# A change to a kernel

A Trainium2 kernel in raw Bass. Each change is traced through the code before it is run; then its result is given, and at the end why.

## The inputs

From the reference program:

~~~python
kernel_name = 'mk_xattn_ffn_d4_seqx_r4_7d67ff'
~~~

The reference program's inputs, by name, type and shape:

~~~text
x: float32 [8, 256, 256]
ctx_1024: float32 [8, 256, 256]
mask_BxS2_bk0: bool [8, 256]
L0_xattn_rms_scale: float32 [256]
L0_xattn_q_w: float32 [4, 256, 64]
L0_xattn_kv_w: float32 [2, 1, 256, 64]
L0_xattn_out_w: float32 [4, 64, 256]
L0_ffn_Wg: float32 [256, 8]
L0_ffn_W1: float32 [8, 256, 512]
L0_ffn_b1: float32 [8, 512]
L0_ffn_W2: float32 [8, 512, 256]
L0_ffn_b2: float32 [8, 256]
L1_xattn_Wq: float32 [256, 256]
L1_xattn_bq: float32 [256]
L1_xattn_Wk: float32 [256, 256]
L1_xattn_bk: float32 [256]
L1_xattn_Wv: float32 [256, 256]
L1_xattn_bv: float32 [256]
L1_xattn_Wo: float32 [256, 256]
L1_xattn_bo: float32 [256]
L1_ffn_gate_W: float32 [256, 8]
L1_ffn_gate_b: float32 [8]
L1_ffn_W1: float32 [8, 256, 512]
L1_ffn_b1: float32 [8, 512]
L1_ffn_W2: float32 [8, 512, 256]
L1_ffn_b2: float32 [8, 256]
L1_ffn_ln_gamma: float32 [256]
L1_ffn_ln_beta: float32 [256]
L2_xattn_ig_kernel: float32 [768, 4]
L2_xattn_ig_bias: float32 [4]
L2_xattn_fg_kernel: float32 [768, 4]
L2_xattn_fg_bias: float32 [4]
L2_xattn_outnorm_weight: float32 [4, 64]
L2_ffn_W_r: float32 [256, 256]
L2_ffn_W_k: float32 [256, 256]
L2_ffn_W_v: float32 [256, 256]
L2_ffn_mu_r: float32 [256]
L2_ffn_mu_k: float32 [256]
L3_xattn_Wq: float32 [256, 256]
L3_xattn_bq: float32 [256]
L3_xattn_Wk: float32 [256, 256]
L3_xattn_bk: float32 [256]
L3_xattn_Wv: float32 [256, 256]
L3_xattn_bv: float32 [256]
L3_xattn_Wo: float32 [256, 256]
L3_xattn_bo: float32 [256]
L3_ffn_router_w: float32 [8, 256]
L3_ffn_router_b: float32 [8]
L3_ffn_W: float32 [8, 256, 512]
L3_ffn_V: float32 [8, 256, 512]
L3_ffn_W_out: float32 [8, 512, 256]
~~~

## The kernel

This version passes the check below. Parts that the changes do not touch are left out, as marked.

~~~python
from contextlib import ExitStack
import numpy as np
import concourse.bass as bass
from concourse import mybir
F32 = mybir.dt.float32
BF16 = mybir.dt.bfloat16
I32 = mybir.dt.int32
U32 = mybir.dt.uint32
U8 = mybir.dt.uint8
ALU = mybir.AluOpType
ACT = mybir.ActivationFunctionType
AX = mybir.AxisListType
P = 128
B, S, D = 8, 256, 256
TPB = S // P
NT = B * TPB
DC = D // P
LN_EPS = 1e-5
E, H = 8, 512
HC = H // P
R = 128
# ... lines 22 to 37 left out
    for sem in sems:
# ... lines 39 to 45 left out
    def sem(n):
        made.append(nc.alloc_semaphore(name + n))
        return made[-1]
# ... lines 49 to 85 left out
    def __init__(self, eng, sem, base=0):
        self.eng, self.sem, self.base, self.n = eng, sem, base, 0
# ... lines 88 to 96 left out
def after(eng, sem, count):
    if count > 0:
        eng.wait_ge(sem, count)
def mha_block(nc, G, ctx, sems, took, layer, ctx_t, rt, incoming=None):
# ... lines 101 to 105 left out
    X, PS, name = G.X, G.PS, layer + "_"
    w, vec, w_landed = G.weights["w_" + layer], G.weights["v_" + layer], G.landed[layer]
    sb = lambda n, shape, dt=F32: ctx.enter_context(nc.sbuf_tensor(name + n, shape, dt))
    sem = lambda n: sems(name + n)
# ... lines 110 to 136 left out
    bo_added, added = sem("bo_added"), sem("added")
# ... lines 138 to 150 left out
    def gpsimd_program(pool):
        pool.wait_ge(w_landed, 16 * 2)
        for b in range(B + 3):
# ... lines 154 to 156 left out
            if b < B:
                pair = slice(TPB * b, TPB * (b + 1))
                pool.wait_ge(var_ready, b + 1)
                pool.tensor_tensor(rstd[:, pair], var_eps[:, pair], G.mhalf(TPB), ALU.pow).then_inc(rstd_ready, 1)
                pool.wait_ge(rstd_ready, b + 1)
                after(pool, xT_done, b)
                for i in range(TPB):
                    t = TPB * b + i
                    ins = pool.tensor_scalar(xn[:, i, :], X[:, t, :], moments[:, t, 0:1], rstd[:, t:t + 1],
                                             ALU.subtract, ALU.mult)
                ins.then_inc(xn_ready, 1)
                pool.wait_ge(xn_ready, b + 1)
                x = X[:, TPB * b:TPB * (b + 1), :]
                pool.tensor_tensor(x, x, bo.unsqueeze(1).to_broadcast([P, TPB, D]), ALU.add).then_inc(bo_added, 1)
# ... lines 171 to 234 left out
    def vector_program(vector):
        arrived = [0]
        def arrive(b, part):
            tiles, pair = (TPB * b, TPB * b + 1), slice(TPB * b, TPB * (b + 1))
            after(vector, arrived_s, arrived[0])
            if part < 2:
                if not incoming:
                    return
                if part == 0:
                    vector.wait_ge(incoming.landed[b % 2], 16 * (b // 2 + 1))
                for i, t in enumerate(tiles):
                    ins = vector.scalar_tensor_tensor(out=X[:, t, :], in0=incoming.ring[:, b % 2, i, part, :],
                                                      scalar=incoming.share[:, part, t:t + 1], in1=X[:, t, :],
                                                      op0=ALU.mult, op1=ALU.add)
                if part:
                    ins.then_inc(summed, 1)
                    vector.wait_ge(summed, b + 1)
                    return
            elif part == 2:
                for t in tiles:
                    ins = vector.bn_stats(stats[:, t, :], X[:, t, :])
            elif part == 3:
                for t in tiles:
                    ins = vector.bn_aggr(moments[:, t, :], stats[:, t, :])
            else:
                vector.tensor_scalar(var_eps[:, pair], moments[:, pair, 1], LN_EPS, None, ALU.add).then_inc(var_ready, 1)
                return
            ins.then_inc(arrived_s, 1)
            arrived[0] += 1
        for part in range(5):
            arrive(0, part)
        vector.memset(nmax[:, :, :, :], 0.0).then_inc(zeros_ready, 1)
        vector.memset(vaug[:, :, :, :, :], 1.0).then_inc(ones_ready, 1)
        for part in range(5):
            arrive(1, part)
# ... lines 270 to 280 left out
        def maximum(n):
# ... lines 282 to 286 left out
            vector.tensor_reduce(nmax[:, p, :, at], ps_s[n % 2][:, :].rearrange("p (k s) -> p k s", s=S),
                                 AX.X, ALU.min).then_inc(max_ready, 1)
# ... lines 289 to 303 left out
        def add(b):
            vector.wait_ge(out_done, b + 1)
            vector.wait_ge(bo_added, b + 1)
            x = X[:, TPB * b:TPB * (b + 1), :]
            vector.tensor_tensor(x, ps_q[:, :].rearrange("p (k d) -> p k d", d=D), x, ALU.add).then_inc(added, 1)
        rt.begin(vector)
        values(0)
        for u in range(LAST + PAIRS):
            b, s = divmod(u, PAIRS)
            if s == 0 and b >= 2:
                vector.wait_ge(added, b - 1)
                rt.moments_of(vector, b - 2)
# ... lines 316 to 321 left out
            if b + 2 < B and 1 <= s <= 5:
                arrive(b + 2, s - 1)
# ... lines 324 to 335 left out
        vector.wait_ge(added, B)
    def tensor_program(pe):
# ... lines 338 to 359 left out
        def project_q(b):
            pe.wait_ge(xnT_ready, b + 1)
            if b:
                after(pe, added, b - 2)
# ... lines 364 to 377 left out
        def scores(u):
# ... lines 379 to 388 left out
            for part in range(TPB):
                at = slice(part * P, (part + 1) * P)
# ... lines 391 to 448 left out
        def count_chosen(b):
            pe.wait_ge(k_ready, min(b + 5, B))
            after(pe, added, b + 2)
# ... lines 452 to 456 left out
        def route(b):
            pe.wait_ge(v_ready, min(b + 4, B))
            after(pe, added, b + 1)
# ... lines 460 to 500 left out
TOKENS = B * S
# ... lines 502 to 504 left out
class Dispatch:
    def __init__(self, nc, G, ctx, sems, name, layer, joint, capacity=None):
        sb = lambda n, shape, dt=F32: ctx.enter_context(nc.sbuf_tensor(name + n, shape, dt))
        sem = lambda n: sems(name + n)
        self.G, self.joint, self.capacity = G, joint, capacity
# ... lines 510 to 512 left out
        self.stats, self.moments = sb("stats", [P, NT, 6]), sb("moments", [P, NT, 2])
        self.var_eps, self.rstd = sb("var_eps", [P, NT]), sb("rstd", [P, NT])
        self.xT = sb("xT", [P, 2, DC, S])
        self.logits, self.best = sb("logits", [P, 2, TPB, E]), sb("best", [P, NT, 8])
        self.best_at = sb("best_at", [P, NT, 8], U32)
        self.expert = sb("expert", [P, NT, 2])
        self.chosen = sb("chosen", [P, 2, TPB, 3, E], BF16)
        self.before, self.ones = sb("before", [P, P], BF16), sb("ones", [P, P], BF16)
        self.rank = sb("rank", [P, TPB, self.W, E])
        self.picked = sb("picked", [P, TPB, 2, E])
        self.src = sb("src", [P, NT, ROW])
        self.running = sb("running", [P, self.W, E])
        self.slot = sb("slot", [P, NT, 2])
        self.slots = sb("slots", [P, NT, 2], U32)
# ... lines 527 to 547 left out
        vector.tensor_copy(self.before[:, :], self.G.const("before"))
# ... lines 549 to 552 left out
    def moments_of(self, vector, b):
        for t in (TPB * b, TPB * b + 1):
            ins = vector.bn_stats(self.stats[:, t, :], self.G.X[:, t, :])
        self.chain(vector, ins)
        for t in (TPB * b, TPB * b + 1):
            ins = vector.bn_aggr(self.moments[:, t, :], self.stats[:, t, :])
        self.chain(vector, ins)
        pair = slice(TPB * b, TPB * (b + 1))
        vector.tensor_scalar(self.var_eps[:, pair], self.moments[:, pair, 1], LN_EPS, None,
                             ALU.add).then_inc(self.moments_ready, 1)
    def root(self, pool, b):
        pair = slice(TPB * b, TPB * (b + 1))
        pool.wait_ge(self.moments_ready, b + 1)
        pool.tensor_tensor(self.rstd[:, pair], self.var_eps[:, pair], self.G.mhalf(TPB), ALU.pow).then_inc(self.rstd_ready, 1)
    def normalize(self, eng, b):
        eng.wait_ge(self.rstd_ready, b + 1)
        for t in (TPB * b, TPB * b + 1):
            ins = eng.tensor_scalar(self.src[:, t, 0:D], self.G.X[:, t, :], self.moments[:, t, 0:1],
                                       self.rstd[:, t:t + 1], ALU.subtract, ALU.mult)
        ins.then_inc(self.xn_ready, 1)
# ... lines 573 to 600 left out
    def choose(self, vector, b):
        pair, q = slice(TPB * b, TPB * (b + 1)), b % 2
        vector.wait_ge(self.logits_done, b + 1)
        after(vector, self.counted, b - 1)
        vector.tensor_tensor(self.logits[:, q, :, :], self.small(b, "logits").rearrange("p (t e) -> p t e", e=E),
                             self.bias[:, :].unsqueeze(1).to_broadcast([P, TPB, E]), ALU.add).then_inc(self.logits_read, 1)
# ... lines 607 to 610 left out
        if not self.joint:
            best = self.best[:, pair, :]
            vector.tensor_tensor(self.weight[:, q, :, :], best, best[:, :, 0:1].to_broadcast([P, TPB, E]),
                                 ALU.subtract).then_inc(self.shifted, 1)
# ... lines 615 to 617 left out
        self.chain(vector, vector.tensor_copy(self.expert[:, pair, :], self.best_at[:, pair, 0:2]))
        self.chain(vector, vector.tensor_tensor(self.chosen[:, q, :, 0:2, :],
                                                self.G.const("iota").unsqueeze(1).unsqueeze(1).to_broadcast([P, TPB, 2, E]),
                                                self.expert[:, pair, :].unsqueeze(3).to_broadcast([P, TPB, 2, E]), ALU.is_equal))
# ... lines 622 to 627 left out
    def count(self, pe, b):
        which = slice(2, 3) if self.joint else slice(0, 2)
        of = lambda t: self.chosen[:, b % 2, t, which, :].rearrange("p k e -> p (k e)")
        n = self.W * E
        rank, total = self.small(b, "rank"), self.small(b, "total")
        before, ones = self.before[:, :], self.ones[:, :]
        pe.wait_ge(self.chosen_ready, b + 1)
        after(pe, self.placed, b)
        pe.matmul(rank[:, 0:n], before, of(0), start=True, stop=True)
        pe.matmul(rank[:, n:2 * n], before, of(1), start=True, stop=False)
        pe.matmul(rank[:, n:2 * n], ones, of(0), start=False, stop=True)
        pe.matmul(total, ones, of(0), start=True, stop=False)
        pe.matmul(total, ones, of(1), start=False, stop=True).then_inc(self.counted, 1)
    def place(self, vector, b):
        pair, q = slice(TPB * b, TPB * (b + 1)), b % 2
        flat = lambda t: t.rearrange("p w e -> p (w e)")
        vector.wait_ge(self.counted, b + 1)
        self.chain(vector, vector.tensor_tensor(self.rank[:, :, :, :].rearrange("p t w e -> p t (w e)"),
                                                self.small(b, "rank").rearrange("p (t n) -> p t n", t=TPB),
                                                flat(self.running[:, :, :]).unsqueeze(1).to_broadcast([P, TPB, self.W * E]),
# ... lines 648 to 651 left out
        if self.joint:
            rank = rank.to_broadcast([P, TPB, 2, E])
        self.chain(vector, vector.tensor_tensor(self.picked[:, :, :, :], self.chosen[:, q, :, 0:2, :], rank, ALU.mult))
        self.chain(vector, vector.tensor_reduce(self.slot[:, pair, :], self.picked[:, :, :, :], AX.X, ALU.add))
        if self.joint:
            vector.tensor_copy(self.src[:, pair, TO:TO + 1], self.expert[:, pair, 0:1])
        else:
            second = self.slot[:, pair, 1:2]
            vector.tensor_scalar(self.src[:, pair, TO:TO + 1], second, 2.0, 1.0, ALU.mult, ALU.add)
            self.chain(vector, vector.tensor_scalar(second, second, 2.0, None, ALU.mult))
            vector.wait_ge(self.weighed, b + 1)
            self.chain(vector, vector.tensor_reduce(self.total[:, :], self.weight[:, q, :, :], AX.X, ALU.add))
            self.chain(vector, vector.reciprocal(self.total[:, :], self.total[:, :]))
            vector.tensor_tensor(self.src[:, pair, SHARE:SHARE + 2], self.weight[:, q, :, 0:2], bcast(self.total[:, :], 2), ALU.mult)
        vector.tensor_copy(self.slots[:, pair, :], self.slot[:, pair, :]).then_inc(self.placed, 1)
# ... lines 667 to 674 left out
    def all_scattered(self):
        return 16 * NT * 2
# ... lines 677 to 679 left out
    def bound(self, vector):
        chain = lambda ins: self.chain(vector, ins)
        region = self.G.const("region").unsqueeze(1).to_broadcast([P, self.W, E])
# ... lines 683 to 685 left out
        chain(vector.tensor_tensor(tiles, self.running[:, :, :], region, ALU.subtract))
# ... lines 687 to 696 left out
        chain(vector.tensor_tensor(first, first, tiles, ALU.subtract))
        chain(vector.scalar_tensor_tensor(out=tiles, in0=region, scalar=1.0 / R, in1=first, op0=ALU.mult, op1=ALU.subtract))
# ... lines 699 to 712 left out
def moe_block(nc, G, ctx, sems, took, name, rt, weights, biases, capacity=None, over_all=True, affine=None, out_rows=None, leaving=None):
    GLU, BOOST = biases is None, affine is not None
# ... lines 715 to 717 left out
    X, PS = G.X, G.PS
    sb = lambda m, shape, dt=F32: ctx.enter_context(nc.sbuf_tensor(name + m, shape, dt))
    sem = lambda n: sems(name + n)
# ... lines 721 to 723 left out
    xt, xT = sb("xt", [P, LATER if BOOST else ROW]), sb("xT", [P, DC, R])
    hT, gate = sb("hT", [P, HC, R]), sb("gate", [P, HC, R]) if GLU else None
    y, z, y2 = sb("y", [P, 2, ROW]), sb("z", [P, 2, D]), sb("y2", [P, D])
    half, base = sb("half", [P, P]), sb("base", [P, 2, D])
# ... lines 728 to 743 stand in the diff
    width = [ROW, LATER]
    pads = [[sb(f"pad{p}{k}", [P, width[p]]) for k in range(2)] for p in range(len(passes))]
    zeroed = sem("zeroed")
# ... lines 747 to 754 left out
        return lambda j: rt.rows(p)[bass.ds(((j + start).with_bounds(min_val=0, max_val=E * CAP_TILES - 1)) * R, R), :]
    def all_stored(eng, at, count):
        pairs = (count + 1) >> 1
# ... lines 758 to 768 stand in the diff
                t = step - behind
                if not 0 <= t < NT:
                    continue
                if k == 0:
                    vector.wait_ge(took_landed[t], 16)
                else:
# ... lines 775 to 812 stand in the diff
        if biases is not None:
# ... lines 814 to 820 stand in the diff
        for p, at in enumerate(passes):
            prime(sync, at.x_landed)
            first = rows_of(sync, p, 0)
# ... lines 824 to 835 left out
            sync.wait_ge(at.xT_ready, PRIMED + count)
            sync.dma_start(xt[:, 0:width[p]], rt.rows(p)[0:R, :]).then_inc(at.x_landed, 16)
            all_stored(sync, at, count)
# ... lines 839 to 848 stand in the diff
            for b in range(B):
                pair = slice(TPB * b, TPB * (b + 1))
                sync.wait_ge(added[1], TPB * (b + 1))
                sync.dma_start(out_rows[:, pair, :], X[:, pair, :]).then_inc(out_stored, 16)
            sync.wait_ge(out_stored, 16 * B)
        sync.wait_ge(passes[-1].x_landed, PRIMED + 16 * count + 16)
        sync.sem_inc(went_on, 1)
    def gpsimd_program(pool):
        for p, at in enumerate(passes):
            for i, k in enumerate((0, 1, 1)):
                at_row = 2 * TOKENS + (3 + 3 * p + i) * R
                pool.dma_start(G.yout[at_row:at_row + R, :], X[:, 0, :]).then_inc(at.stored[k], 16)
# ... lines 861 to 866 left out
        if BOOST:
            rt.pad(pool, 1, pads[1], range(E))
        for p, at in enumerate(passes):
            away, width = (G.rows[1], ROW) if BOOST and p == 0 else (G.yout, D)
            count = pool.value_load(rt.bounds[0:1, p, 0, E - 1:E], min_val=1, max_val=TILES)
            if p:
# ... lines 873 to 880 stand in the diff
                    pool.sem_inc(went_on, 1)
                    if k:
                        pool.wait_ge(at.stored[1], 32 + 16 * j)
# ... lines 884 to 897 stand in the diff
            eng.dma_start(up[q][i][:, :, :], weights[i][e].rearrange("(c p) n -> p c n", p=P)).then_inc(weights_landed[q], 16)
        eng.dma_start(down[q][:, :, :], weights[UP][e].rearrange("(c p) n -> p c n", p=P)).then_inc(weights_landed[q], 16)
    def scalar_program(act):
        rt.turned(act, B - 1)
        if BOOST:
# ... lines 903 to 905 left out
        if not BOOST:
# ... lines 907 to 911 left out
        for p, at in enumerate(passes):
# ... lines 913 to 916 left out
            def expert(e, lo, hi):
                n = E * p + e
                if n + WB - 1 < E * len(passes):
                    if e:
                        act.wait_ge(at.y_done, PRIMED + lo)
                    elif p:
# ... lines 923 to 936 left out
    def vector_program(vector):
        def lay_pads():
            lo, _ = CONST["pads"]
            trash, none, beside = (G.consts[:, lo + k:lo + k + 1] for k in range(3))
            tiles = [pad for of in pads for pad in of]
# ... lines 942 to 945 left out
            for p in range(len(passes)):
                for k in range(2):
                    vector.tensor_scalar(pads[p][k][:, TOK:TOK + 1], trash, float(R * k), None, ALU.add)
                    if BOOST and p == 0:
# ... lines 950 to 952 left out
        rt.moments_of(vector, B - 1)
        rt.place(vector, B - 2)
        rt.normalize(vector, B - 1)
# ... lines 956 to 960 left out
        if BOOST:
            shares(vector.memset(y[:, :, D:ROW], 0.0))
            shares(vector.tensor_scalar(half[:, :], G.const("ident"), 0.5, None, ALU.mult))
        if not BOOST:
            vector.tensor_tensor(weight[:, :, :], rt.best[:, :, :], rt.best[:, :, 0:1].to_broadcast([P, NT, 8]),
                                 ALU.subtract).then_inc(shifted, 1)
# ... lines 967 to 970 left out
        def share_out():
            vector.wait_ge(weight_ready, 1)
            shares(vector.tensor_reduce(total[:, :], weight[:, :, :] if over_all else weight[:, :, 0:2], AX.X, ALU.add))
# ... lines 974 to 983 left out
        for p, at in enumerate(passes):
# ... lines 985 to 1005 left out
            if not BOOST:
                share_out()
            def expert(e, lo, hi):
                with vector.Fori(lo, hi) as j:
# ... lines 1010 to 1035 left out
                    if not BOOST:
# ... lines 1037 to 1043 left out
                    elif p:
# ... lines 1045 to 1048 left out
                                                    in1=base[:, bass.ds(j % 2, 1), :].rearrange("p o d -> p (o d)"),
                                                    op0=ALU.mult, op1=ALU.add).then_inc(at.y_ready, 1)
                    else:
                        vector.tensor_tensor(out_to(y), ps_y[:, 0:D], b2[:, e, :], ALU.add).then_inc(at.y_ready, 1)
# ... lines 1053 to 1061 stand in the diff
        rt.count(pe, B - 2)
        keep_busy(pe, G, PS[7], 6)
        rt.turn(pe, B - 1)
# ... lines 1065 to 1109 left out
def shared(nc, ctx, name):
    sems = semaphores(nc, ctx, name)
    return sems, ctx.enter_context(nc.sbuf_tensor(name + "took", [P, NT, 2, D], F32))
class Handed:
    def __init__(self, nc, G, ctx, sems):
        self.yout = G.yout
        self.ring = ctx.enter_context(nc.sbuf_tensor("ring", [P, 2, TPB, 2, D], F32))
        self.share = ctx.enter_context(nc.sbuf_tensor("ring_share", [P, 2, NT], F32))
        self.landed = [sems(f"ring{r}_landed") for r in range(2)]
    def load(self, eng, b):
        rows = self.yout[2 * S * b:2 * S * (b + 1), :].rearrange("(i p k) d -> p i (k d)", i=TPB, k=2)
# ... lines 1121 to 1126 left out
def l0(nc, G, a, handed):
    with ExitStack() as ctx:
        sems, took = shared(nc, ctx, "l0_")
        rt = Dispatch(nc, G, ctx, sems, "r0_", "route0", True)
        attend = l0_attention(nc, G, ctx, sems, took, a, rt)
        experts = moe_block(nc, G, ctx, sems, took, "f0_", rt, (a["W1_0"], a["W2_0"]), (a["b1_0"], a["b2_0"]), leaving=handed)
        in_one_block(nc, G.PS, rt, attend, experts)
def l1(nc, G, a, handed):
    with ExitStack() as ctx:
        sems, took = shared(nc, ctx, "l1_")
        rt = Dispatch(nc, G, ctx, sems, "r1_", "route1", False)
        attend = mha_block(nc, G, ctx, sems, took, "mha1", a["ctxT"], rt, handed)
        experts = moe_block(nc, G, ctx, sems, took, "f1_", rt, (a["W1_1"], a["W2_1"]), (a["b1_1"], a["b2_1"]), affine=a["affine1"])
        in_one_block(nc, G.PS, rt, attend, experts)
def l3(nc, G, a):
    with ExitStack() as ctx:
        sems, took = shared(nc, ctx, "l3_")
        rt = Dispatch(nc, G, ctx, sems, "r3_", "route3", True, CAPACITY)
        attend = mha_block(nc, G, ctx, sems, took, "mha3", a["ctxT"], rt)
        experts = moe_block(nc, G, ctx, sems, took, "f3_", rt, (a["W_3"], a["V_3"], a["Wout_3"]), None, capacity=CAPACITY,
# ... lines 1147 to 1149 left out
def l0_attention(nc, G, ctx, sems, took, a, rt):
    HEADS, DH, HALF = 4, 64, 32
    RMS_EPS = 1e-6
    X, PS, name = G.X, G.PS, "a0_"
    sb = lambda n, shape, dt=F32: ctx.enter_context(nc.sbuf_tensor(name + n, shape, dt))
    sem = lambda n: sems(name + n)
    w, wk, wv, gain = (G.weights[n] for n in ("w_att0", "wk_att0", "wv_att0", "gain_att0"))
    context = sb("context", [P, NT, D])
    mask, fill = sb("mask", [P, B, S], U8), sb("fill", [P, B, S], BF16)
    kept = took[:, 8:12, :, :].rearrange("p a i s -> p (a i) s")
    share = sb("share", [P, P], BF16)
    stats, moments = sb("stats", [P, NT, 6]), sb("moments", [P, NT, 2])
    c_stats, c_moments = sb("c_stats", [P, NT, 6]), sb("c_moments", [P, NT, 2])
    square = sb("square", [P, TPB])
    squares, factors = sb("squares", [P, B, 2 * TPB]), sb("factors", [P, B, 2 * TPB])
    xn, cn, xnT, cnT = (took[:, at, :, :] for at in range(12, 16))
# ... lines 1166 to 1169 left out
    prob, probT = took[:, 0:HEADS, :, :], took[:, HEADS:2 * HEADS, :, :]
    encT = sb("encT", [P, DC, S])
    x_in, c_in = [sem(f"x{b}_in") for b in range(B)], [sem(f"c{b}_in") for b in range(B)]
# ... lines 1173 to 1180 left out
    scaled, p_done, copied, pv_done = sem("scaled"), sem("p_done"), sem("copied"), sem("pv_done")
    encT_ready, out_done, added = sem("encT_ready"), sem("out_done"), sem("added")
    ps_x, ps_k, ps_o, ps_p, ps_s = PS[0], PS[1], PS[2], PS[3], PS[4:8]
    def sync_program(sync):
        def load(b, c):
            pair = slice(TPB * b, TPB * (b + 1))
            sync.dma_start(X[:, pair, :], G.x_rows[:, pair, :]).then_inc(x_in[b], 16)
            if c:
                sync.dma_start(context[:, pair, :], G.ctx_rows[:, pair, :]).then_inc(c_in[b], 16)
# ... lines 1190 to 1200 left out
    def gpsimd_program(pool):
        def roots(b):
            pool.wait_ge(squares_ready, b + 1)
            pool.tensor_tensor(factors[:, b, :], squares[:, b, :], G.mhalf(2 * TPB), ALU.pow).then_inc(factors_ready, 1)
# ... lines 1205 to 1207 left out
        for w_ in range(B + 1):
            if w_ + 2 < B:
                roots(w_ + 2)
            if 0 < w_ < B:
                rt.root(pool, w_ - 1)
                rt.normalize(pool, w_ - 1)
            if w_ >= 3:
                rt.scatter(pool, w_ - 3)
    def scalar_program(act):
# ... lines 1217 to 1219 left out
        act.dma_start(mask[:, :, :].rearrange("p b s -> p (b s)"), a["kept"].to_broadcast([P, B * S])).then_inc(mask_in, 16)
        def normalize(b):
            act.wait_ge(c_in[b], 16)
            act.wait_ge(factors_ready, b + 1)
            after(act, xT_done, b)
            for i in range(TPB):
                ins = act.activation(cn[:, i, :], context[:, TPB * b + i, :], ACT.Copy,
                                     scale=factors[:, b, TPB + i:TPB + i + 1])
            ins.then_inc(cn_ready, 1)
# ... lines 1229 to 1259 left out
        normalize(0)
# ... lines 1261 to 1263 left out
        normalize(1)
        keys(0)
        values(0)
        for w_ in range(B + 1):
# ... lines 1268 to 1284 left out
            if w_ + 2 < B:
                normalize(w_ + 2)
# ... lines 1287 to 1293 left out
    def vector_program(vector):
        step = Chain(vector, chain_s)
        vector.memset(share[:, :], 1.0 / HALF).then_inc(share_ready, 1)
        def moments_in(b):
            pair = slice(TPB * b, TPB * (b + 1))
            vector.wait_ge(x_in[b], 16)
            for t in (TPB * b, TPB * b + 1):
                vector.bn_stats(stats[:, t, :], X[:, t, :])
            vector.wait_ge(c_in[b], 16)
            for t in (TPB * b, TPB * b + 1):
                ins = vector.bn_stats(c_stats[:, t, :], context[:, t, :])
            step(ins)
            for t in (TPB * b, TPB * b + 1):
                vector.bn_aggr(moments[:, t, :], stats[:, t, :])
                ins = vector.bn_aggr(c_moments[:, t, :], c_stats[:, t, :])
            step(ins)
            vector.tensor_scalar(squares[:, b, 0:TPB], moments[:, pair, 1], 1.0 + RMS_EPS, RMS_EPS * LN_EPS,
                                 ALU.mult, ALU.add)
            step(vector.tensor_tensor(square[:, :], c_moments[:, pair, 0], c_moments[:, pair, 0], ALU.mult))
            vector.scalar_tensor_tensor(out=squares[:, b, TPB:2 * TPB], in0=square[:, :], scalar=RMS_EPS,
                                        in1=c_moments[:, pair, 1], op0=ALU.add, op1=ALU.add).then_inc(squares_ready, 1)
        def normalize(b):
            vector.wait_ge(factors_ready, b + 1)
            after(vector, xT_done, b)
            for i in range(TPB):
                t = TPB * b + i
                ins = vector.tensor_scalar(xn[:, i, :], X[:, t, :], moments[:, t, 0:1], factors[:, b, i:i + 1],
                                           ALU.subtract, ALU.mult)
            ins.then_inc(xn_ready, 1)
# ... lines 1323 to 1326 left out
        def turn_q(b):
# ... lines 1328 to 1330 left out
            for to, factor in ((by_cos, "cosq"), (by_sin, "sinq")):
                ins = vector.tensor_tensor(to[:, :, :], halves, G.const(factor).unsqueeze(1).to_broadcast([P, 2, S]), ALU.mult)
# ... lines 1333 to 1335 left out
            vector.tensor_tensor(q[:, 0, :], by_cos[:, 0, :], by_sin[:, 1, :], ALU.subtract)
            vector.tensor_tensor(q[:, 1, :], by_cos[:, 1, :], by_sin[:, 0, :], ALU.add).then_inc(q_ready, 1)
        def maximum(b, h):
            vector.wait_ge(s_done, HEADS * b + h + 1)
            vector.tensor_reduce(nmax[:, b % 2, h, :], ps_s[h][:, :].rearrange("p (i s) -> p i s", s=S),
                                 AX.X, ALU.min).then_inc(max_ready, 1)
        def reciprocal(b, h):
# ... lines 1343 to 1345 left out
            vector.tensor_tensor(prob[:, h, :, :], prob[:, h, :, :], bcast(recip[:, b % 2, h, :], S), ALU.mult).then_inc(scaled, 1)
        def add(b):
            vector.wait_ge(out_done, b + 1)
            x = X[:, TPB * b:TPB * (b + 1), :]
            vector.tensor_tensor(x, ps_o[:, :].rearrange("p (i d) -> p i d", d=D), x, ALU.add).then_inc(added, 1)
        moments_in(0)
        vector.wait_ge(G.landed["att0"], 16 * 4)
        step(vector.tensor_scalar(gain[:, :], gain[:, :], 1.0, None, ALU.add))
        for c in range(DC):
            for part in (w[:, 0, c, :], wk[:, c, :], wv[:, c, :]):
                ins = vector.tensor_scalar(part, part, gain[:, c:c + 1], None, ALU.mult)
        ins.then_inc(scaled_w, 1)
        normalize(0)
# ... lines 1359 to 1364 left out
        normalize(1)
        rt.begin(vector)
        for w_ in range(B + 1):
# ... lines 1368 to 1387 left out
            if 0 < w_ < B:
                vector.wait_ge(added, w_)
                rt.moments_of(vector, w_ - 1)
            if w_ + 2 < B:
                normalize(w_ + 2)
# ... lines 1393 to 1396 left out
        vector.wait_ge(added, B)
    def tensor_program(pe):
# ... lines 1399 to 1436 left out
        def scores(b):
# ... lines 1438 to 1440 left out
            for i in range(TPB):
                for part in (None, 0, 1):
                    for h in range(HEADS):
                        rows, to = slice(HALF * h, HALF * (h + 1)), ps_s[h][:, i * S:(i + 1) * S]
                        if part is None:
                            pe.matmul(to, share[rows, :], fill[rows, b, :], start=True, stop=False)
                            continue
# ... lines 1448 to 1450 left out
        def turn_probabilities(b, h):
            n = HEADS * b + h
            pe.wait_ge(scaled, n + 1)
# ... lines 1454 to 1458 left out
        def values(b, j):
            pe.wait_ge(copied, HEADS * b + 2 * (j + 1))
            pe.wait_ge(v_ready, b + 1)
            after(pe, added, b)
# ... lines 1463 to 1494 left out
        for w_ in range(B + 1):
# ... lines 1496 to 1524 left out
                route(w_ - 2, w_)
    return Programs(sync_program, gpsimd_program, scalar_program, vector_program, tensor_program)
def l2(nc, G, a):
# ... lines 1528 to 1539 stand in the diff
        numT, sumT = sb("numT", [P, DC, S]), sb("sumT", [P, S])
        stats, moments = sb("stats", [P, 2, TPB, 6]), sb("moments", [P, B, TPB, 2])
        var_eps, rstd = sb("var_eps", [P, B, TPB]), sb("rstd", [P, B, TPB])
        f_stats, f_moments = sb("f_stats", [P, 2, TPB, 6]), sb("f_moments", [P, B, TPB, 2])
# ... lines 1544 to 1556 left out
        ctx_in, w_in = [sem(f"ctx{b}_in") for b in range(B)], sem("w_in")
# ... lines 1558 to 1569 left out
        h_ready, gained, added = sem("h_ready"), sem("gained"), sem("added")
# ... lines 1571 to 1576 left out
        z_at, f_at, m_at, gT_at = (slice(0, 16), slice(16, 24), slice(24, 32), slice(128, 128 + S))
        by_tile = lambda ap: ap.rearrange("p (k n) -> p k n", k=TPB)
        lines = slice(0, P, LINE)
        pair = lambda b: slice(TPB * b, TPB * (b + 1))
        BLOCKS = ((0, 0, 0), (1, S, P))
# ... lines 1582 to 1591 stand in the diff
            def normalize(b):
                root_of(b)
                pool.wait_ge(rstd_ready, b + 1)
                after(pool, xT_done, b - 1)
                for i in range(TPB):
                    ins = pool.tensor_scalar(xn[:, b % 2, i, :], X[:, TPB * b + i, :], moments[:, b, i, 0:1],
                                             rstd[:, b, i:i + 1], ALU.subtract, ALU.mult)
                ins.then_inc(xn_ready, 1)
            def f_normalize(b):
                pool.wait_ge(f_var_ready, b + 1)
                pool.tensor_tensor(f_rstd[:, b, :], f_var_eps[:, b, :], G.mhalf(TPB), ALU.pow).then_inc(f_rstd_ready, 1)
                pool.wait_ge(f_rstd_ready, b + 1)
                after(pool, fT_done, b)
                for i in range(TPB):
                    ins = pool.tensor_scalar(fxn[:, i, :], X[:, TPB * b + i, :], f_moments[:, b, i, 0:1],
                                             f_rstd[:, b, i:i + 1], ALU.subtract, ALU.mult)
                ins.then_inc(fxn_ready, 1)
            def finish(b):
                pool.wait_ge(total_ready, b + 1)
                pool.tensor_tensor(root[:, :, :].rearrange("p k n -> p (k n)"), total[:, :, :].rearrange("p k n -> p (k n)"),
                                   G.mhalf(TPB * HEADS), ALU.pow).then_inc(root_ready, 1)
                pool.wait_ge(h_ready, b + 1)
                pool.tensor_tensor(h[:, :, :], h[:, :, :], out_gain[:, :].unsqueeze(1).to_broadcast([P, TPB, D]),
                                   ALU.mult).then_inc(gained, 1)
                pool.wait_ge(gained, b + 1)
                x = X[:, pair(b), :]
                pool.tensor_tensor(x, x, h[:, :, :], ALU.add).then_inc(added, 1)
            def f_add(b):
# ... lines 1620 to 1632 stand in the diff
                    f_add(w_ - 2)
            pool.wait_ge(f_added, B)
        @block.scalar
        def _(act):
# ... lines 1637 to 1639 left out
            def values_in(b):
                act.wait_ge(centred, b + 1)
                act.copy(v[:, pair(b), :].rearrange("p k d -> p (k d)"), ps_o[b % 2][:, :]).then_inc(v_ready, 1)
# ... lines 1643 to 1717 left out
                    f_turned(w_ - 1)
                if w_ + 2 < B:
                    x_turned(w_ + 2)
# ... lines 1721 to 1735 stand in the diff
                for i in range(TPB):
                    ins = vector.tensor_scalar(xn[:, b % 2, i, :], X[:, TPB * b + i, :], moments[:, b, i, 0:1],
                                               rstd[:, b, i:i + 1], ALU.subtract, ALU.mult)
                ins.then_inc(first_ready, 1)
            def f_mean_and_var(b):
                vector.wait_ge(added, b + 1)
                moments_of(f_moments, f_stats, f_var_eps, f_var_ready, b)
            def gates_in(b):
                vector.wait_ge(gates_done, b + 1)
                after(vector, g_ready, b)
                after(vector, lf_ready, b)
                step(vector.tensor_tensor(z[:, :, :], by_tile(ps_g[:, z_at]),
                                          gate_bias[:, :].unsqueeze(1).to_broadcast([P, TPB, 2 * HEADS]), ALU.add))
                vector.scalar_tensor_tensor(out=soft[:, :, :], in0=z[:, :, HEADS:], scalar=-1.0, in1=z[:, :, HEADS:],
                                            op0=ALU.mult, op1=ALU.max).then_inc(abs_ready, 1)
            def log_forget(b):
                vector.wait_ge(soft_ready, b + 1)
                after(vector, summed, b)
                vector.scalar_tensor_tensor(out=lf[:, :, :], in0=z[:, :, HEADS:], scalar=0.0, in1=soft[:, :, :],
                                            op0=ALU.min, op1=ALU.subtract).then_inc(lf_ready, 1)
            def gains(b):
# ... lines 1757 to 1762 left out
                vector.tensor_tensor(g[:, b % 2, :, lines], z[:, :, 0:HEADS], top[:, :, :], ALU.subtract).then_inc(g_ready, 1)
# ... lines 1764 to 1784 left out
            def norms(b):
# ... lines 1786 to 1799 left out
                step(vector.tensor_reduce(total[:, :, :].rearrange("p k n -> p (k n)"),
                                          square[:, :, :].rearrange("p k (h v) -> p (k h) v", v=DH), AX.X, ALU.add))
                vector.scalar_tensor_tensor(out=total[:, :, :], in0=total[:, :, :], scalar=1.0 / DH, in1=small[:, :, :],
                                            op0=ALU.mult, op1=ALU.add).then_inc(total_ready, 1)
            def scale(b):
                vector.wait_ge(root_ready, b + 1)
                after(vector, added, b)
# ... lines 1807 to 1809 left out
            def mix(b, i, done):
                if i:
                    vector.wait_ge(fT_ready, b + 1)
                    after(vector, r_mixed, b)
                    step(vector.tensor_tensor(step_x[:, :, :], fT[:, :, 1:S + 1], fT[:, :, 0:S], ALU.subtract))
# ... lines 1815 to 1819 left out
            def outputs(b):
                vector.wait_ge(v_done, b + 1)
                vector.wait_ge(recep_ready, b + 1)
# ... lines 1823 to 1842 stand in the diff
            vector.wait_ge(w_in, 16 * 4)
            for w_ in range(B + 2):
                now, more = w_ < B, w_ + 1 < B
                if now:
                    weigh(w_, 0)
# ... lines 1848 to 1853 stand in the diff
                    mean_and_var(w_ + 2)
# ... lines 1855 to 1860 stand in the diff
                if now:
                    keep_sums(w_)
                if more:
# ... lines 1864 to 1876 left out
        def _(pe):
# ... lines 1878 to 1909 left out
            def sum_up(b):
                pe.wait_ge(lf_ready, b + 1)
                at = lambda k: slice(f_at.start + HEADS * k, f_at.start + HEADS * (k + 1))
# ... lines 1913 to 1926 left out
            def spread(b, c):
# ... lines 1928 to 1932 left out
                for to, lo, masked in ((0, 0, True), (P, P, False), (S, P, True)):
# ... lines 1934 to 1936 left out
                    for j in range(2):
                        line = slice(LINE * (2 * c + j), LINE * (2 * c + j + 1))
# ... lines 1939 to 1941 left out
            def qk(b, c):
# ... lines 1943 to 1946 left out
                for k, to, lo in BLOCKS:
                    for j in range(2):
                        half = slice(DH * j, DH * (j + 1))
# ... lines 1950 to 2060 left out
class Shared:
    def __init__(self, X, consts, PS):
        self.X, self.consts, self.PS = X, consts, PS
# ... lines 2064 to 2066 left out
    def mhalf(self, n):
        return self.const("half")[:, 0:n]
# ... lines 2069 to 2075 left out
def build(nc, a, out):
    x_rows = a["x"].rearrange("b (k p) d -> p (b k) d", p=P)
    out_rows = out.rearrange("b (k p) d -> p (b k) d", p=P)
    with ExitStack() as ctx:
        X = ctx.enter_context(nc.sbuf_tensor("X", [P, NT, D], F32))
        consts = ctx.enter_context(nc.sbuf_tensor("consts", [P, CONSTS], F32))
        PS = [ctx.enter_context(nc.psum_tensor(f"bank{i}", [P, 512], F32)) for i in range(8)]
        stored = ctx.enter_context(nc.semaphore("stored"))
        G = Shared(X, consts, PS)
        G.weights, G.landed = {}, {}
        for layer, parts in KEPT.items():
            G.landed[layer] = ctx.enter_context(nc.semaphore(f"weights_{layer}_landed"))
            for n, shape in parts:
                G.weights[n] = ctx.enter_context(nc.sbuf_tensor("kept_" + n, [P] + shape, F32))
        G.out_rows, G.out_written = out_rows, False
        G.rows = [nc.dram_tensor(f"rows{i}", ((i + 1) * (SPARE + 2 * R), ROW), F32, kind="Internal").ap() for i in range(2)]
        G.yout = nc.dram_tensor("yout", (2 * TOKENS + 9 * R, D), F32, kind="Internal").ap()
        G.x_rows, G.ctx_rows = x_rows, a["ctx"].rearrange("b (k p) d -> p (b k) d", p=P)
        def keep(eng, layer):
            for n, shape in KEPT[layer]:
# ... lines 2096 to 2098 left out
                elif len(shape) == 2:
# ... lines 2100 to 2103 left out
        G.keep = keep
        for layer in LAYERS:
            layer(nc, G, a)
        with nc.Block() as block:
            @block.sync
            def _(sync):
                if not G.out_written:
                    sync.dma_start(out_rows, X[:, :, :]).then_inc(stored, 16)
# ... lines 2112 to 2119 left out
def constants():
# ... lines 2121 to 2130 left out
    put("token", 2 * (P * np.arange(NT)[None, :] + p))
# ... lines 2132 to 2153 left out
def kernel(**inputs):
# ... lines 2155 to 2181 left out
    laid["affine1"] = cat(rows(i["L1_ffn_ln_gamma"]), rows(i["L1_ffn_ln_beta"]))
# ... lines 2183 to 2203 left out
~~~

## The check

Each version is built for the chip and then run in the instruction-level simulator with its race detector on. The run must end, and the outputs must be finite and agree with the reference within bounds. A version can fail by a data race, a semaphore race, a deadlock, NaN or inf, wrong values, a read of memory that it has not written, or a refusal by the build. The simulator fills memory that was never written with NaN and refuses most reads of bytes that still belong to an earlier tile. The race detector takes semaphore waits and drains, with what follows from them, as order. Queue order serves between TensorE's matmuls and transposes, except in the row-tile case below; on another engine it does not order a compute instruction's write after an earlier compute instruction's read, whatever the distance. It also counts as data races, when nothing orders them, two engines on one PSUM bank and 32-partition quadrant, reads included; two matmuls from different row tiles of one tiling mode into one bank and quadrant; and two Pool instructions in which different Q7 cores both read or both write the same 16 partitions, the cores being counted from each operand's start partition. A wait on an engine's compute instruction covers its earlier compute instructions. Most reads of SBUF or PSUM bytes last written under another tensor's name are refused, padding included.

## Change 1, to the kernel above

~~~diff
--- before.py
+++ after.py
@@ -728,16 +728,12 @@
     marks, to = sb("marks", [P, TILES + 1, 4]), sb("to", [P, 2], U32)
     weight, total = sb("weight", [P, NT, 8]), sb("total", [P, NT])
     share, kept = leaving.share if leaving else sb("share", [P, 2, NT]), sb("kept", [P, NT, 2])
-    gamma_beta = sb("gamma_beta", [P, 2, D])
-    z_stats, z_moments = sb("z_stats", [P, NT, 6]), sb("z_moments", [P, NT, 2])
-    z_var, z_rstd = sb("z_var", [P, NT]), sb("z_rstd", [P, NT])
+    beta = sb("beta", [P, D])
     biases_landed, affine_landed = sem("biases_landed"), sem("affine_landed")
     weights_landed = [sem(f"weights{q}_landed") for q in range(WB)]
     shifted, weight_ready, share_s = sem("shifted"), sem("weight_ready"), sem("shares")
     took_landed = [sem(f"took{t}_landed") for t in range(NT)]
-    added, stats_done = [sem("first_added"), sem("both_added")], sem("stats_done")
-    z_ready, z_root, scaled, gained, out_stored = sem("z_ready"), sem("z_root"), sem("scaled"), sem("gained"), sem("out_stored")
-    shifted_x = sem("shifted_x")
+    added, out_stored = [sem("first_added"), sem("both_added")], sem("out_stored")
     went_on = sem("went_on")
     ps_t, ps_y, ps_h = PS[4], PS[5], [PS[6], PS[7]]
     passes = [Pass(sem, p) for p in range(2 if BOOST else 1)]
@@ -758,11 +754,6 @@
         for k in range(2):
             eng.wait_ge(at.stored[k], 16 * (k + 1) + 16 * pairs)
             eng.sem_inc(went_on, 1)
-    def gain(pool, b):
-        pair = slice(TPB * b, TPB * (b + 1))
-        pool.wait_ge(scaled, b + 1)
-        pool.tensor_tensor(took[:, pair, 1, :], took[:, pair, 1, :],
-                           gamma_beta[:, 0, :].unsqueeze(1).to_broadcast([P, TPB, D]), ALU.mult).then_inc(gained, 1)
     def combine(vector):
         for step in range(NT + 1):
             for behind, k in ((0, 0), (1, 1)):
@@ -775,38 +766,6 @@
                     vector.wait_ge(added[0], t + 1)
                 vector.scalar_tensor_tensor(out=X[:, t, :], in0=took[:, t, k, :], scalar=share[:, k, t:t + 1],
                                             in1=X[:, t, :], op0=ALU.mult, op1=ALU.add).then_inc(added[k], 1)
-    def fuse(vector):
-        def finish(b):
-            pair = slice(TPB * b, TPB * (b + 1))
-            vector.wait_ge(z_root, b + 1)
-            for t in (TPB * b, TPB * b + 1):
-                ins = vector.tensor_scalar(took[:, t, 1, :], took[:, t, 0, :], z_moments[:, t, 0:1], z_rstd[:, t:t + 1],
-                                           ALU.subtract, ALU.mult)
-            ins.then_inc(scaled, 1)
-        def add(b):
-            x = X[:, TPB * b:TPB * (b + 1), :]
-            vector.wait_ge(shifted_x, b + 1)
-            vector.wait_ge(gained, b + 1)
-            vector.tensor_tensor(x, x, took[:, TPB * b:TPB * (b + 1), 1, :], ALU.add)
-        for b in range(B):
-            pair = slice(TPB * b, TPB * (b + 1))
-            for t in (TPB * b, TPB * b + 1):
-                vector.wait_ge(took_landed[t], 16)
-                ins = vector.bn_stats(z_stats[:, t, :], took[:, t, 0, :])
-            ins.then_inc(stats_done, 1)
-            if b >= 2:
-                add(b - 2)
-            vector.wait_ge(stats_done, 2 * b + 1)
-            for t in (TPB * b, TPB * b + 1):
-                ins = vector.bn_aggr(z_moments[:, t, :], z_stats[:, t, :])
-            ins.then_inc(stats_done, 1)
-            vector.wait_ge(stats_done, 2 * b + 2)
-            vector.tensor_scalar(z_var[:, pair], z_moments[:, pair, 1], LN_EPS, None, ALU.add).then_inc(z_ready, 1)
-            if b:
-                finish(b - 1)
-        add(B - 2)
-        finish(B - 1)
-        add(B - 1)
     def sync_program(sync):
         for n in range(WB - 1):
             load(sync, n)
@@ -814,7 +773,7 @@
             sync.dma_start(b1[:, :, :].rearrange("p e c -> p (e c)"), biases[0]).then_inc(biases_landed, 16)
             sync.dma_start(b2[:, :, :].rearrange("p e d -> p (e d)"), biases[1]).then_inc(biases_landed, 16)
         if BOOST:
-            sync.dma_start(gamma_beta[:, :, :].rearrange("p i d -> p (i d)"), affine).then_inc(affine_landed, 16)
+            sync.dma_start(beta[:, :], affine[:, D:2 * D]).then_inc(affine_landed, 16)
         sync.wait_ge(rt.ends_ready, 1)
         rt.pad(sync, 0, pads[0], (0,))
         sync.wait_ge(rt.bounds_ready, 1)
@@ -839,10 +798,7 @@
         if leaving:
             for b in range(2):
                 leaving.load(sync, b)
-        for t in () if leaving else range(NT):
-            if BOOST:
-                sync.dma_start(took[:, t, 0, :], G.yout[P * t:P * (t + 1), :]).then_inc(took_landed[t], 16)
-                continue
+        for t in () if leaving or BOOST else range(NT):
             sync.dma_start(took[:, t, :, :].rearrange("p k d -> p (k d)"),
                            G.yout[2 * P * t:2 * P * (t + 1), :].rearrange("(p k) d -> p (k d)", k=2)).then_inc(took_landed[t], 16)
         if out_rows is not None:
@@ -873,8 +829,7 @@
                 pool.wait_ge(affine_landed, 16)
                 for b in range(B):
                     x = X[:, TPB * b:TPB * (b + 1), :]
-                    pool.tensor_tensor(x, x, gamma_beta[:, 1, :].unsqueeze(1).to_broadcast([P, TPB, D]),
-                                       ALU.add).then_inc(shifted_x, 1)
+                    pool.tensor_tensor(x, x, beta[:, :].unsqueeze(1).to_broadcast([P, TPB, D]), ALU.add)
             with pool.Fori(0, (count + 1) >> 1) as j:
                 for k in range(2):
                     pool.wait_ge(at.y_ready, PRIMED + 2 * j + k + 1)
@@ -884,14 +839,6 @@
                         pool.sem_inc(went_on, 1)
                     pool.indirect_dma_start(away[:, :], bass.IndirectOffsetOnAxis(to[:, k:k + 1], 0),
                                             (z if p else y)[:, k, 0:width], None).then_inc(at.stored[k], 16)
-        if BOOST:
-            for b in range(B):
-                pair = slice(TPB * b, TPB * (b + 1))
-                pool.wait_ge(z_ready, b + 1)
-                pool.tensor_tensor(z_rstd[:, pair], z_var[:, pair], G.mhalf(TPB), ALU.pow).then_inc(z_root, 1)
-                if b:
-                    gain(pool, b - 1)
-            gain(pool, B - 1)
     def load(eng, n):
         q, e = n % WB, n % E
         for i in reversed(range(UP)):
@@ -1053,9 +1000,7 @@
             count = each_expert(ends, expert)
             vector.wait_ge(at.y_ready, PRIMED + count)
             vector.sem_inc(at.y_ready, 1)
-        if BOOST:
-            fuse(vector)
-        elif not leaving:
+        if not leaving and not BOOST:
             combine(vector)
     def tensor_program(pe):
         pe.wait_ge(rt.w_landed, 32)
@@ -1528,12 +1473,18 @@
     HEADS, DH = 4, 64
     LINE = 32
     BEYOND = 2.0e38
+    RING = 3
     X, PS, name = G.X, G.PS, "l2_"
     with ExitStack() as ctx:
         sb = lambda n, shape, dt=F32: ctx.enter_context(nc.sbuf_tensor(name + n, shape, dt))
         sem = semaphores(nc, ctx, name)
         gates_w, gate_bias, out_gain = (G.weights[n] for n in ("gates_2", "gate_bias_2", "out_gain_2"))
         ctxT = sb("ctxT", [P, B, DC, S])
+        fused, gamma = sb("fused", [P, RING, TPB, D]), sb("gamma", [P, D])
+        z_stats, z_moments = sb("z_stats", [P, 2, TPB, 6]), sb("z_moments", [P, B, TPB, 2])
+        z_var, z_rstd = sb("z_var", [P, B, TPB]), sb("z_rstd", [P, B, TPB])
+        fused_in, gamma_in = [sem(f"fused{r}_in") for r in range(RING)], sem("gamma_in")
+        z_ready, z_root, z_scaled, z_gained, z_added = sem("z_ready"), sem("z_root"), sem("z_scaled"), sem("z_gained"), sem("z_added")
         w, mu = sb("w", [P, 3, DC, D]), sb("mu", [P, 2, DC])
         ident_b, beyond = sb("ident_b", [P, P], BF16), sb("beyond", [P, P], BF16)
         v = sb("v", [P, NT, D])
@@ -1582,10 +1533,29 @@
         block = ctx.enter_context(nc.Block())
         @block.sync
         def _(sync):
+            def arrive(b):
+                after(sync, z_added, b - RING + 1)
+                sync.dma_start(fused[:, b % RING, :, :], G.yout[S * b:S * (b + 1), :].rearrange("(i p) d -> p i d", p=P)).then_inc(fused_in[b % RING], 16)
+            arrive(0)
+            sync.dma_start(gamma[:, :], a["affine1"][:, 0:D]).then_inc(gamma_in, 16)
             for b in range(B):
                 sync.dma_start(ctxT[:, b, :, :], a["ctxT"][b].rearrange("(c p) s -> p c s", p=P)).then_inc(ctx_in[b], 16)
+                if 0 < b < RING:
+                    arrive(b)
+            for b in range(RING, B):
+                arrive(b)
         @block.gpsimd
         def _(pool):
+            def z_root_of(b):
+                pool.wait_ge(z_ready, b + 1)
+                pool.tensor_tensor(z_rstd[:, b, :], z_var[:, b, :], G.mhalf(TPB), ALU.pow).then_inc(z_root, 1)
+            def z_add(b):
+                pool.wait_ge(z_scaled, b + 1)
+                z_ = fused[:, b % RING, :, :]
+                pool.tensor_tensor(z_, z_, gamma[:, :].unsqueeze(1).to_broadcast([P, TPB, D]), ALU.mult).then_inc(z_gained, 1)
+                pool.wait_ge(z_gained, b + 1)
+                x = X[:, pair(b), :]
+                pool.tensor_tensor(x, x, z_, ALU.add).then_inc(z_added, 1)
             def root_of(b):
                 pool.wait_ge(var_ready, b + 1)
                 pool.tensor_tensor(rstd[:, b, :], var_eps[:, b, :], G.mhalf(TPB), ALU.pow).then_inc(rstd_ready, 1)
@@ -1620,13 +1590,24 @@
                 pool.wait_ge(out_ready, b + 1)
                 x = X[:, pair(b), :]
                 pool.tensor_tensor(x, x, out[:, :, :], ALU.add).then_inc(f_added, 1)
-            for b in range(2):
-                root_of(b)
+            z_root_of(0)
+            pool.wait_ge(gamma_in, 16)
+            z_add(0)
+            root_of(0)
+            z_root_of(1)
+            z_add(1)
+            root_of(1)
+            z_root_of(2)
+            z_add(2)
             for w_ in range(B + 2):
                 if 0 < w_ <= B:
                     f_normalize(w_ - 1)
+                if w_ + 3 < B:
+                    z_root_of(w_ + 3)
                 if w_ + 2 < B:
                     normalize(w_ + 2)
+                if w_ + 3 < B:
+                    z_add(w_ + 3)
                 if w_ < B:
                     finish(w_)
                 if w_ >= 2:
@@ -1721,15 +1702,25 @@
         @block.vector
         def _(vector):
             step = Chain(vector, chain_s)
-            def moments_of(of, stats_of, eps_of, ready, b):
+            def moments_of(of, stats_of, eps_of, ready, b, x=None):
                 for i in range(TPB):
-                    ins = vector.bn_stats(stats_of[:, b % 2, i, :], X[:, TPB * b + i, :])
+                    ins = vector.bn_stats(stats_of[:, b % 2, i, :], X[:, TPB * b + i, :] if x is None else x[:, i, :])
                 step(ins)
                 for i in range(TPB):
                     ins = vector.bn_aggr(of[:, b, i, :], stats_of[:, b % 2, i, :])
                 step(ins)
                 vector.tensor_scalar(eps_of[:, b, :], of[:, b, :, 1], LN_EPS, None, ALU.add).then_inc(ready, 1)
+            def z_mean_and_var(b):
+                vector.wait_ge(fused_in[b % RING], 16 * (b // RING + 1))
+                moments_of(z_moments, z_stats, z_var, z_ready, b, fused[:, b % RING, :, :])
+            def z_normalize(b):
+                vector.wait_ge(z_root, b + 1)
+                for i in range(TPB):
+                    z_ = fused[:, b % RING, i, :]
+                    ins = vector.tensor_scalar(z_, z_, z_moments[:, b, i, 0:1], z_rstd[:, b, i:i + 1], ALU.subtract, ALU.mult)
+                ins.then_inc(z_scaled, 1)
             def mean_and_var(b):
+                vector.wait_ge(z_added, b + 1)
                 moments_of(moments, stats, var_eps, var_ready, b)
             def normalize(b):
                 vector.wait_ge(rstd_ready, b + 1)
@@ -1823,20 +1814,26 @@
                 after(vector, f_added, b)
                 vector.tensor_tensor(out[:, :, :].rearrange("p k d -> p (k d)"), ps_s[1][:, :],
                                      recep[:, :, :].rearrange("p k d -> p (k d)"), ALU.mult).then_inc(out_ready, 1)
-            mean_and_var(0)
+            z_mean_and_var(0)
             vector.wait_ge(G.landed["mlstm"], 16 * 3)
             vector.tensor_tensor(gates_w[:, 1, :, :], gates_w[:, 1, :, :], gates_w[:, 2, :, :], ALU.add).then_inc(gates_summed, 1)
+            z_normalize(0)
             vector.memset(fT[:, :, 0:1], 0.0)
             vector.memset(zeros[:, :], 0.0)
-            normalize(0)
             vector.memset(g[:, :, :, :], 0.0).then_inc(laid, 1)
-            mean_and_var(1)
+            z_mean_and_var(1)
+            mean_and_var(0)
             vector.tensor_copy(ident_b[:, :], G.const("ident"))
             vector.tensor_scalar(beyond[:, :], G.const("upto"), -BEYOND, BEYOND, ALU.mult, ALU.add).then_inc(laid, 1)
+            normalize(0)
+            z_normalize(1)
+            z_mean_and_var(2)
             vector.wait_ge(laid, 2)
+            gates_in(0)
+            z_normalize(2)
+            mean_and_var(1)
+            log_forget(0)
             normalize(1)
-            gates_in(0)
-            log_forget(0)
             gains(0)
             maxima(0)
             tops(0)
@@ -1848,6 +1845,8 @@
                     weigh(w_, 1)
                 if 0 < w_ <= B:
                     f_mean_and_var(w_ - 1)
+                if w_ + 3 < B:
+                    z_mean_and_var(w_ + 3)
                 if more:
                     gates_in(w_ + 1)
                 if w_ + 2 < B:
@@ -1855,6 +1854,8 @@
                 if now:
                     weigh(w_, 2)
                     weigh(w_, 3)
+                if w_ + 3 < B:
+                    z_normalize(w_ + 3)
                 if more:
                     log_forget(w_ + 1)
                     gains(w_ + 1)
~~~

### Trace

**Step 1. The hunks in order.**
- `moe_block` allocations: `gamma_beta`, the `z_*` buffers and six semaphores go. `beta` [P, D] arrives, and `added` and `out_stored` stay.
- `gain` and `fuse` go, and with them the reads of `took[:, t, 0, :]` and of `shifted_x`, `scaled` and `gained`.
- The affine load now takes `affine[:, D:2 * D]` into `beta`.
- The final `took` loads are skipped for `leaving or BOOST`.
- Pool's beta addition loses its `shifted_x` increment. Pool's tail of pow and gain goes.
- `combine` runs only if `not leaving and not BOOST`.
- `l2` gains `fused` (ring of 3), `gamma`, `z_stats`, `z_moments`, `z_var`, `z_rstd` and nine semaphores.
- `l2` sync gains `arrive`. Pool gains `z_root_of`, `z_add`, a new prologue and two loop calls. Vector gains `z_mean_and_var` and `z_normalize`, a `z_added` wait in `mean_and_var`, a reordered prologue and two loop calls.

**Step 2. Do removed semaphores leave a waiter in `moe_block`?** `shifted_x`, `gained`, `scaled`, `z_ready` and `z_root` were waited on only inside `fuse`, `gain` and Pool's tail, as far as printed, and all three are deleted. `took_landed` is still waited on by `combine`. For layer 3, `leaving` and `BOOST` are both false, so loads and `combine` both run. For layer 1 neither runs, and for layer 0 `leaving` blocks both. The conditions match.

**Step 3. Is `yout` complete before `l2` reads it?** The printed `all_stored(sync, at, count)` makes the sync engine itself wait for `at.stored[k]` at `16 * (k + 1) + 16 * pairs`, per pass. The `arrive(0)` DMA is issued later on that same engine. The Trainium skill's DMA page says that a dependent DMA must be issued after the first one's completion semaphore is waited on, and this sequence does that.

**Step 4. Does beta's addition, now without an increment, race with `l2`?** The first `l2` access to X is Pool's `pool.tensor_tensor(x, x, z_, ALU.add)` in `z_add`. It follows `pool.wait_ge(z_gained, b + 1)`, which waits on a later Pool instruction and so covers the beta additions on that engine. Both operands start at partition 0, so each Q7 core meets its own partitions. Vector reads X only after `vector.wait_ge(z_added, b + 1)`. This place is ordered.

**Step 5. The ring.** `arrive(b)` waits for `z_added >= b - 2`.
- b = 0, 1, 2: no wait, slots 0, 1, 2.
- b = 3: waits for 1, slot 0, freed by `z_add(0)`, the slot's last reader. `fused_in[0]` goes to 32, and the waiter asks for `16 * (3 // 3 + 1)` = 32.
- b = 7: waits for 5, slot 1, last held by b = 4. `fused_in[1]` reaches 48, and the waiter asks for 48.

Each semaphore has one DMA in flight at a time, so no increments mix.

**Step 6. Operands and space.** `gamma` is written by a DMA and Pool waits for `gamma_in` at 16. Every Pool operand is in SBUF. Vector's in-place `tensor_scalar` takes two fp32 scalars in SBUF starting at partition 0, as does its input. The bytes added in `l2` are 6144 + 1024 + 96 + 128 + 64 + 64 = 7520 per partition. The layer's total cannot be formed, because lines 1544 to 1556 are left out.

**Step 7. Pool's prologue, with its waits.** Each engine executes its own stream, so a blocked wait holds back everything behind it.
1. `z_root_of(0)`: `z_ready >= 1`, then `z_root` = 1.
2. `gamma_in`, then `z_add(0)`: `z_scaled >= 1`, then `z_added` = 1.
3. `root_of(0)`: `var_ready >= 1`, then `rstd_ready` = 1.
4. `z_root_of(1)`: `z_ready >= 2`, then `z_root` = 2.
5. `z_add(1)`: `z_scaled >= 2`, then `z_added` = 2.
6. `root_of(1)`: `var_ready >= 2`.
7. `z_root_of(2)`: `z_ready >= 3`, then `z_root` = 3.
8. `z_add(2)`.

**Step 8. Vector's prologue against it.**
- `z_mean_and_var(0)` gives `z_ready` = 1. Pool's item 1 proceeds.
- `z_normalize(0)` waits for `z_root >= 1`, which is met, and gives `z_scaled` = 1. Pool's item 2 proceeds.
- `z_mean_and_var(1)` gives `z_ready` = 2.
- `mean_and_var(0)` waits for `z_added >= 1`, which is met, and gives `var_ready` = 1. Pool's items 3 and 4 proceed, so `rstd_ready` = 1 and `z_root` = 2.
- `normalize(0)` waits for `rstd_ready >= 1`: met.
- `z_normalize(1)` waits for `z_root >= 2`: met. `z_scaled` = 2, so Pool's item 5 proceeds and `z_added` = 2.
- `z_mean_and_var(2)` gives `z_ready` = 3.
- `gates_in(0)` waits for `gates_done >= 1` from TensorE. The TensorE prologue is left out, so whether it reaches gates of block 0 without `normalize(1)` is not visible.
- `z_normalize(2)` runs `vector.wait_ge(z_root, b + 1)` with b = 2, so it needs `z_root >= 3`.
- `mean_and_var(1)` comes next and would bring `var_ready` to 2.

**Step 9. Can `z_root` reach 3?** Its only increment is `G.mhalf(TPB), ALU.pow).then_inc(z_root, 1)` in `z_root_of`. The third call is item 7 of Pool's prologue, directly behind `root_of(1)`. `root_of(1)` runs `pool.wait_ge(var_ready, b + 1)` with b = 1 and so needs `var_ready >= 2`. `var_ready` is raised by `moments_of(moments, stats, var_eps, var_ready, b)` in `mean_and_var`. The other `moments_of` calls raise `z_ready` and `f_var_ready`. The second `mean_and_var` call is `mean_and_var(1)`, which on Vector stands behind `z_normalize(2)`.

So Pool holds at `var_ready` = 1 wanting 2, and Vector holds at `z_root` = 2 wanting 3. Each one's release sits behind the other's wait. `z_ready` = 3 is already there but does not help, because Pool has not reached `z_root_of(2)`. No data or timing alters this, since both orders are fixed in the streams.

**Step 10. Does the unseen part remove it?** If `gates_done` never arrives, Vector stops one call earlier, at `gates_in(0)`. It still has not run `mean_and_var(1)`, so Pool still stands at `root_of(1)`. Either way the run does not end.

**Step 11. The main loop, briefly.** At w_ = 0, Pool runs `z_root_of(3)`, `normalize(2)` and `z_add(3)`. Vector runs `z_mean_and_var(3)`, `gates_in(1)`, `mean_and_var(2)` and `z_normalize(3)`. Here the root comes before Pool's wait on `var_ready`, so the same crossing does not recur. The prologue has the two the other way round.

**Step 12. Weighing.** No race or illegal operand was found in the printed lines, and the space total is open but its growth is small. The crossed waits in the `l2` prologue are certain on every schedule: Pool in `root_of(1)`, Vector in `z_normalize(2)` or just before it. The forecast is a deadlock in layer 2, met before any output is written.

Verdict before the run: it deadlocks (chance of passing: 3 in 100).

### Result

The version deadlocked.

~~~text
DeadlockException: Deadlock detected!
simulate(): machine quiescent with 38 timeline(s) still parked — deadlock:
  core 0 I-11921: parked on SemWait { wait: SyncWait { sync_type: semaphore, id: 116, ant_name: Some("l2_z_added"), wait_mode: sem_ge_imm, wait_value: Some(3), wait_reg: None }, receive_overhead_ns: 0 }
  core 0 I-11944: parked on SemWait { wait: SyncWait { sync_type: semaphore, id: 132, ant_name: Some("l2_var_ready"), wait_mode: sem_ge_imm, wait_value: Some(2), wait_reg: None }, receive_overhead_ns: 35 }
  core 0 I-12149: parked on SemWait { wait: SyncWait { sync_type: semaphore, id: 130, ant_name: Some("l2_centred"), wait_mode: sem_ge_imm, wait_value: Some(4), wait_reg: None }, receive_overhead_ns: 8 }
[cut]
~~~

## Trying a fix

Step 9 found this: the timeline parked on `l2_var_ready` for 2 is Pool's `root_of(1)`, with `z_root_of(2)` behind it. Moving `mean_and_var(1)` ahead of `z_normalize(2)`, and `normalize(1)` ahead of `gates_in(0)` as before the change, also settles step 8's open question.

~~~diff
--- before.py
+++ after.py
@@ -1830,9 +1830,9 @@
             z_mean_and_var(2)
             vector.wait_ge(laid, 2)
+            mean_and_var(1)
+            normalize(1)
             gates_in(0)
             z_normalize(2)
-            mean_and_var(1)
             log_forget(0)
-            normalize(1)
             gains(0)
             maxima(0)
~~~

After `z_add(1)`, `mean_and_var(1)` can raise `var_ready` to 2. Pool then passes `root_of(1)` and raises `z_root` to 3 before Vector needs it. No count or buffer changes, and block 1 is again normalized before `gates_in(0)`, so on that point left-out TensorE and ScalarE prologues meet their old order. What remains is a hidden fault in the main loop, where `z_add` precedes `finish`, or in the unformed space total; neither looks likely. Chance of passing: 87 in 100.

The patched version passed the check.

The pass confirms that the patched order ends the deadlock; it was not run on a chip. It cures the fault. The try says that it settles step 8's question; it does not, but makes it moot. `normalize(1)` ahead of `gates_in(0)` was not tested alone, and gives up the place ahead of `mean_and_var(1)` and `normalize(1)` that the change gave `gates_in(0)`. Moving only `z_normalize(2)` behind `mean_and_var(1)` would also uncross the waits, but it was not run, and it rests on `gates_in(0)` returning without `normalize(1)`, which the left-out TensorE lines decide.

## Why change 1 failed

An engine does not pass its own blocked wait. The rule is applied to the streams in the code; the Trainium skill's overview page gives each engine its own instruction stream, synchronized only through semaphores. Before the change, no `z_root` wait stood in `l2`: Pool ran `root_of(0)` and `root_of(1)` with nothing between. A chip would hang too.

The trace in hindsight. The forecast was right, by the real cause, and step 9 decided it. The message bears out Pool's half of the crossing; Vector's half comes from the code. Step 8 left open whether `gates_in(0)` returns without `normalize(1)`. Step 10 had shown that the verdict does not depend on it. The space doubt of step 6 was settled when the build of change 1 reached the simulator, so it was no longer open when the try named it. Step 3 relies on `all_stored`, part of whose surroundings is left out, and step 2's reading of layer 3 rests on a call to `moe_block` whose last lines are left out. No second fault was named, and the patched version's pass shows none.

To carry over. When a change interleaves a new chain of handshakes into the streams of two or more engines, write their wait and increment orders side by side with their counts, and check that no increment stands behind a wait whose release stands, directly or through further engines, behind that increment's own waiter.
